# A change to a kernel

A Trainium2 kernel in raw Bass. Each change is traced through the code before it is run; then its result is given, and at the end why.

## The inputs

From the reference program:

~~~python
kernel_name = 'mk_recurrent_d1_jaxref_r8_d6ab42'
_drawn_inputs = setup_inputs
def setup_inputs(seed: int=0):
    np.random.seed(seed)
    _w = jnp.asarray
    def _L0_attn_setup():
        import jax, jax.numpy as jnp
        import numpy as np
        B, L, D, DIN, S, R, K = (2, 128, 128, 256, 16, 64, 4)
        key = jax.random.key(seed)
        ks = jax.random.split(key, 8)
        f = lambda k, sh, sc: jax.random.normal(k, sh, jnp.float32) * sc
        return {'x': f(ks[0], (B, L, D), 1.0), 'norm_w': jnp.ones((D,), jnp.float32), 'W_in': f(ks[1], (D, 2 * DIN), D ** (-0.5)), 'conv_w': f(ks[2], (DIN, 1, K), 0.5), 'conv_b': jnp.zeros((DIN,), jnp.float32), 'W_x': f(ks[3], (DIN, R + 2 * S), DIN ** (-0.5)), 'W_dt': f(ks[4], (R, DIN), R ** (-0.5)), 'b_dt': f(ks[5], (DIN,), 0.1), 'A_log': jnp.log(jnp.broadcast_to(jnp.arange(1, S + 1, dtype=jnp.float32), (DIN, S))), 'D_skip': jnp.ones((DIN,), jnp.float32), 'W_out': f(ks[6], (DIN, D), DIN ** (-0.5))}
    _L0_attn_in = _L0_attn_setup()
    def _L0_ffn_setup():
        import jax, jax.numpy as jnp
        import numpy as np
        E = 8
        D = 128
        H = 256
        TOP_K = 2
        key = jax.random.key(seed)
        k_x, k_g, k_w1, k_w2 = jax.random.split(key, 4)
        B, S = (4, 256)
        inp = {'input': jax.random.normal(k_x, (B, S, D), dtype=jnp.float32), 'Wg': jax.random.normal(k_g, (D, E), dtype=jnp.float32) * 0.02, 'W1': jax.random.normal(k_w1, (E, D, H), dtype=jnp.float32) * 0.02, 'b1': jnp.zeros((E, H), dtype=jnp.float32), 'W2': jax.random.normal(k_w2, (E, H, D), dtype=jnp.float32) * 0.02, 'b2': jnp.zeros((E, D), dtype=jnp.float32)}
        return inp
    _L0_ffn_in = _L0_ffn_setup()
    _d = {'L0_attn_x': _L0_attn_in['x'], 'L0_attn_norm_w': _L0_attn_in['norm_w'], 'L0_attn_W_in': _L0_attn_in['W_in'], 'L0_attn_conv_w': _L0_attn_in['conv_w'], 'L0_attn_conv_b': _L0_attn_in['conv_b'], 'L0_attn_W_x': _L0_attn_in['W_x'], 'L0_attn_W_dt': _L0_attn_in['W_dt'], 'L0_attn_b_dt': _L0_attn_in['b_dt'], 'L0_attn_A_log': _L0_attn_in['A_log'], 'L0_attn_D_skip': _L0_attn_in['D_skip'], 'L0_attn_W_out': _L0_attn_in['W_out'], 'L0_ffn_Wg': _L0_ffn_in['Wg'], 'L0_ffn_W1': _L0_ffn_in['W1'], 'L0_ffn_b1': _L0_ffn_in['b1'], 'L0_ffn_W2': _L0_ffn_in['W2'], 'L0_ffn_b2': _L0_ffn_in['b2']}
    _x0 = _d['L0_attn_x']
    _d['L0_attn_x'] = jax.random.normal(jax.random.fold_in(jax.random.key(seed), 1), (8, 256, 128), dtype=_x0.dtype)
    del _x0
    return _d
def setup_inputs(seed=0):
    import zlib
    import numpy as np
    out = dict(_drawn_inputs(seed))
    spreads = {'L0_attn_norm_w': (1.0, 0.6),
     'L0_attn_conv_b': (0.0, 0.8),
     'L0_attn_D_skip': (1.0, 0.6),
     'L0_ffn_b1': (0.0, 0.77),
     'L0_ffn_b2': (0.0, 0.1)}
    factors = {'L0_attn_W_dt': 4.717, 'L0_attn_b_dt': 8.0, 'L0_attn_A_log': 8.0}
    for name, (base, spread) in spreads.items():
        noise = np.random.default_rng([zlib.crc32(name.encode()), seed]).standard_normal(out[name].shape)
        drawn = base * np.exp(spread * noise) if base else spread * noise
        out[name] = jnp.asarray(drawn.astype(out[name].dtype))
    for name, factor in factors.items():
        out[name] = (out[name] * factor).astype(out[name].dtype)
    return out
~~~

## The kernel

This version passes the check below. Parts that the changes do not touch are left out, as marked.

~~~python
from contextlib import ExitStack
import concourse.bass as bass
from concourse import mybir
ALU = mybir.AluOpType
ACT = mybir.ActivationFunctionType
AX = mybir.AxisListType
F32 = mybir.dt.float32
BF16 = mybir.dt.bfloat16
P = 128
BATCH, SEQ, D = 8, 256, 128
DIN, STATES, RANK, TAPS = 256, 16, 64, 4
EXPERTS, HID = 8, 256
TOP = 2
PADS = EXPERTS - TOP
EPS = 1e-5
TOK = BATCH * SEQ
CH = 512
BPC = CH // SEQ
TPC = CH // P
CHUNKS = TOK // CH
TILES = TOK // P
NORM = [range(0, TPC // 2), range(TPC // 2, TPC), range(TPC, TILES)]
DB = DIN // P
GROUP = 4
GD = P // GROUP
QUADS = STATES // GROUP
BLOCKS = DIN // GD
PAIRS = BLOCKS // 2
PER_CHUNK = QUADS * PAIRS
PER_HALF = PER_CHUNK // DB
HALF_PAIRS = PAIRS // DB
UNITS = CHUNKS * PER_CHUNK
HALF = 2 * PER_CHUNK
DEC_RING, HS_RING, HC_RING, YSC_RING = 4, 3, 4, 2
HB = HID // P
PAD = TAPS - 1
FAR = 1.0e28
V_B1, V_BDT, V_CB, V_DS, V_NW, V_END = 0, 16, 18, 20, 22, 23
PRE_JOBS = ["tr", "xc0", "xc1", "dt", "tn", "v0", "v1", "B0", "e0", "e1", "B1"]
FIRST = [(0, 0), (1, 0), (0, 1), (1, 1), (2, 0), (2, 1), (3, 0), (3, 1)]
EARLY = {
    0: ["gl", "m1b", "m0b", "z1"], 1: ["m0a", "z0"], 3: ["m1a"], 9: ["gs"], 10: ["gb"],
}
TABLE = [{
    1: ["tr"], 3: ["xc1"], 4: ["xc0"], 6: ["z1"], 9: ["z0"], 11: ["y0"], 12: ["dt"], 13: ["tn"],
# ... lines 46 to 63 left out
STEPS = [{
# ... lines 65 to 78 left out
START = {
    "second": [0], "gate": [1, 2, 2, 2, 3, 3, 4, 4, 4, 4, 5, 5, 8], "gate_e": [0], "gate_p": [7], "third": [9],
}
AHEAD = [2, 9, 4, 3, 4, 2, 2, 4, 0, 2, 2, 1, 2, 3, 1, 3, 0, 3, 5, 1, 3, 3, 2, 3, 4, 3, 2, 2, 2, 2, 2, 3]
LEAD = 3
LAG = 7
DVE_EXPERTS = [13, 31]
AUX = 3
FIRST_B = 2
FIRST_SUM = 9
BUSY = {"row": 14, "tr": 2, "xc1": 2}
THIRDS, PIECE = 3, CH * STATES // P
OWN = {"o"} | {f"{a}{i}" for a in "e" for i in range(2)} | {f"y{e}" for e in range(EXPERTS)} | {f"m{e}{b}" for e in range(EXPERTS) for b in "ab"}
SLOTS = {n: [(j, 0) for j in EARLY[n]] for n in EARLY}
for c in range(CHUNKS):
    for n, jobs in TABLE[c].items():
        SLOTS.setdefault(HALF * c + n, []).extend((j, c if j in OWN else c + 1) for job in jobs
# ... lines 96 to 98 left out
SLOTS = {n: SLOTS[n] for n in sorted(SLOTS)}
PRE = [("B", int(j[1])) if j[0] == "B" else (j, 0) for j in PRE_JOBS]
JOBS = PRE + [(j, k) for n in SLOTS for j, k in SLOTS[n] if j[-1] != "<"]
STARTED = {(j[:-1], k) for n in SLOTS for j, k in SLOTS[n] if j[-1] == "<"}
def place(n):
    k, b = n // PER_CHUNK, n // PER_HALF % DB
    if n < PER_HALF:
        return k, *FIRST[n]
    return k, n // HALF_PAIRS % QUADS, HALF_PAIRS * b + n % HALF_PAIRS
def by_dve(job, k):
    return job in ("gl", "o") or (job, k) in (("xc0", 0), ("B", 0)) or job[0] == "y" and EXPERTS * k + int(job[1]) in DVE_EXPERTS
def at_slot(n):
    m, r = divmod(n, 2 * HALF_PAIRS)
    scans = (1, 3) if m == 0 else (2, 3)
    return r in scans, HALF_PAIRS * m + (r // 2 if m == 0 else r % 2)
END_SLOT = max(max(SLOTS), CHUNKS * HALF + LAG)
GATE_STEPS = 6
GATE_POOL = 2
def steps_at(n, name):
    found = [(0, i) for i, m in enumerate(START.get(name, [])) if m == n]
    for c in range(CHUNKS):
        found += [(c + 1, i) for i, m in enumerate(STEPS[c].get(name, [])) if HALF * c + m == n]
    return found
def mamba_moe(nc, x, norm_w, W_in, conv_w, conv_b, W_x, W_dt, b_dt, A_log, D_skip, W_out,
              Wg, W1, b1, W2, b2, out):
    with ExitStack() as ctx:
        def sb(name, shape, dt=F32):
            return ctx.enter_context(nc.sbuf_tensor(name, shape, dt))
        def sem(name):
            return ctx.enter_context(nc.semaphore(name))
# ... lines 129 to 157 left out
        cols = sb("cols", [P, V_END])
        alog = sb("alog", [P, BLOCKS, QUADS, GROUP])
        negA = sb("negA", [P, BLOCKS, QUADS])
        ident = sb("ident", [P, P])
# ... lines 162 to 164 left out
        rsel = sb("rsel", [P, GD])
# ... lines 166 to 187 left out
        hs = sb("hs", [P, HS_RING, 2, CH])
        hc = sb("hc", [P, HC_RING, 2, CH])
        taps = hc[:, 0].rearrange("p a b -> p (a b)").rearrange("p (d k) -> p d k", k=TAPS)
        B_first = hc[:, HC_RING - 1]
        hT = sb("hT", [P, 2, HB, CH])
        ysc = sb("ysc", [P, YSC_RING, CH])
        rows = ysc[0:V_END, 0, 0:P]
        csel = ysc[:, YSC_RING - 1, 0:2 * P].rearrange("p (q i d) -> p q i d", q=2, i=GROUP)
        bc_rows = nc.dram_tensor("bc_rows", [CHUNKS, 2 * STATES, CH], F32, kind="Internal").ap()
        def banks(name, n):
            return ctx.enter_context(nc.psum_tensor(name, [P, n, CH], F32))
        pdbu = banks("pdbu", 4)
        py = banks("py", 1)
        px = [banks(f"px{i}", 1)[:, 0, :] for i in range(AUX)]
        x_in = [sem("x_first"), sem("x_second"), sem("x_rest")]
        w_rows, w_in, w_tap, w_proj, w_moe = sem("w_rows"), sem("w_in"), sem("w_tap"), sem("w_proj"), sem("w_moe")
        w_rows_soft, w_row, w_alog = sem("w_rows_soft"), sem("w_row"), sem("w_alog")
        consts = sem("consts")
        setup, tapped, selected = sem("setup"), sem("tapped"), sem("selected")
        rows_half, tr_half, xr_half = sem("rows_half"), sem("tr_half"), sem("xr_half")
        u_spread, u_copied = sem("u_spread"), sem("u_copied")
        vec_t, vec_c, expA, negated = sem("vec_t"), sem("vec_c"), sem("expA"), sem("negated")
        ln_mv, ln_ve, ln_rstd, ln_xn = sem("ln_mv"), sem("ln_ve"), sem("ln_rstd"), sem("ln_xn")
        ln_st, off_done = sem("ln_st"), sem("off_done")
        rms_me, rms_r, rms_xr = sem("rms_me"), sem("rms_r"), sem("rms_xr")
        silu_done, sz_done = sem("silu_done"), sem("sz_done")
        conv_step, silu_first = sem("conv_step"), sem("silu_first")
        last_sg_done, base_done, last_done = sem("last_sg_done"), sem("base_done"), sem("last_done")
        acc_added = sem("acc_added")
        b_in, third_step, third_done = sem("b_in"), sem("third_step"), sem("third_done")
        third_set, third_in = sem("third_set"), [sem(f"third_in{i}") for i in range(2)]
        c_out, c_in = sem("c_out"), [sem(f"c_in{i}") for i in range(2)]
        rep_in, rep_soft = [sem(f"rep_in{i}") for i in range(PAIRS)], sem("rep_soft")
        u_done, far_done, first_done = sem("u_done"), sem("far_done"), sem("first_done")
        padded = sem("padded")
        gate_exp, gate_step, gate_pool = sem("gate_exp"), sem("gate_step"), sem("gate_pool")
        filled = sem("filled")
        act_emptied, dve_emptied = sem("act_emptied"), sem("dve_emptied")
        decay_done, dbu_done, scan_done, hc_done = sem("decay_done"), sem("dbu_done"), sem("scan_done"), sem("hc_done")
        hc_last = sem("hc_last")
        tap_done, convolved = sem("tap_done"), sem("convolved")
        reduced = sem("reduced")
        yg_done, yg_half = sem("yg_done"), sem("yg_half")
        half_emptied, half_filled = sem("half_emptied"), sem("half_filled")
        g_done, sg_done, o_done, stored = sem("g_done"), sem("sg_done"), sem("o_done"), sem("stored")
        N_REP = 16 * 2 * GROUP
        N_SETUP, N_SELECTED = 3, QUADS + DB + 1
        N_ROWS, N_SOFT, N_PROJ, N_MOE = 2, 3, 3, 3 + TPC
        xv_dram = x.rearrange("b (h p) d -> p (b h) d", p=P)
        ov_dram = out.rearrange("b (h p) d -> p (b h) d", p=P)
        order_a = [job for job in JOBS if not by_dve(*job) and (job[0] != "B" or job[1] < FIRST_B)]
        order_v = [job for job in JOBS if by_dve(*job)]
        def bank_of(job, k):
            return px[JOBS.index((job, k)) % AUX]
        def wait_filled(eng, job, k):
            eng.wait_ge(filled, JOBS.index((job, k)) + 1)
        def tap(t):
            return xi[:, t - 1, :] if t < TAPS - 1 else xr[:, :, :].rearrange("p t d -> p (t d)")
        def wait_emptied(eng, job, k):
            if job == "B" and k >= FIRST_B:
                eng.wait_ge(dbu_done, HALF_PAIRS * (k + 1))
            elif by_dve(job, k):
                eng.wait_ge(dve_emptied, order_v.index((job, k)) + 1)
            else:
                eng.wait_ge(act_emptied, order_a.index((job, k)) + 1)
        def wait_silu(eng, kind, k, b):
            if kind == "z":
                eng.wait_ge(sz_done, DB * k + b + 1)
            elif k == 0:
                eng.wait_ge(silu_first, 1) if b == 0 else wait_emptied(eng, "xc1", 0)
            else:
                eng.wait_ge(silu_done, DB * (k - 1) + b + 1)
        def wait_all_emptied(eng, jobs, k):
            wait_emptied(eng, max(jobs, key=lambda job: JOBS.index((job, k))), k)
        pool_experts = [(k, e) for k in range(CHUNKS) for e in range(EXPERTS) if not by_dve(f"y{e}", k)]
        def wait_added(eng, k, e):
            if e < 0:
                wait_emptied(eng, "gb", k)
            elif by_dve(f"y{e}", k):
                wait_emptied(eng, f"y{e}", k)
            else:
                eng.wait_ge(acc_added, pool_experts.index((k, e)) + 1)
        def wait_replicas(eng, k, pair):
            if (k, pair) == (0, 0):
                wait_emptied(eng, "e1", 0)
            elif (k, pair) == (0, 1):
                eng.wait_ge(rep_in[1], N_REP // 2)
                eng.wait_ge(rep_soft, N_REP // 2)
            else:
                eng.wait_ge(rep_in[pair], N_REP * (k + (pair > 1)) + (N_REP // 2 if pair == 1 else 0))
        def decays(n):
            return 2 * n
        def replicas(eng, q, soft=False):
            b, r = divmod(q * GD, P)
            for i in range(GROUP):
                eng.dma_start(rep[GD * i:GD * (i + 1), q], dt_u[r:r + GD, b])\
                    .then_inc(rep_soft if soft else rep_in[q // 2], 16)
        block = ctx.enter_context(nc.Block())
        @block.sync
        def _(sp):
            sp.dma_start(x_sb[:, 0, 0:TPC // 2], xv_dram[:, 0:TPC // 2, :]).then_inc(x_in[0], 16)
            sp.dma_start(win[:, :], W_in[:, :]).then_inc(w_in, 16)
            sp.dma_start(rows[V_NW:V_NW + 1, :], norm_w.rearrange("(b p) -> b p", p=P)).then_inc(w_rows, 16)
            sp.dma_start(rows[V_B1:V_B1 + 16, :], b1.rearrange("e (b p) -> (e b) p", p=P)).then_inc(w_rows, 16)
            sp.dma_start(wx[:, :, :], W_x.rearrange("(b p) n -> p b n", p=P)).then_inc(w_proj, 16)
            sp.dma_start(wdt[0:RANK, :], W_dt[:, :]).then_inc(w_proj, 16)
            for i in range(GROUP):
                sp.dma_start(alog[GD * i:GD * (i + 1)].rearrange("p q j s -> p q (j s)"),
                             A_log.rearrange("(q d) s -> d q s", d=GD)).then_inc(w_alog, 16)
            sp.dma_start(x_sb[:, 1:CHUNKS], xv_dram[:, TPC:TILES, :].rearrange("p (c t) d -> p c t d", t=TPC))\
                .then_inc(x_in[2], 16)
            sp.dma_start(wg[:, :], Wg[:, :]).then_inc(w_proj, 16)
            sp.dma_start(w1[:, :, :], W1.rearrange("e d h -> d e h")).then_inc(w_moe, 16)
            sp.dma_start(w2[:, :, :, :], W2.rearrange("e (b p) d -> p e b d", p=P)).then_inc(w_moe, 16)
            sp.dma_start(wout[:, :, :], W_out.rearrange("(b p) n -> p b n", p=P)).then_inc(w_moe, 16)
            sp.wait_ge(consts, 2)
            for i in range(TPC):
                sp.dma_start(b2d[i * EXPERTS:(i + 1) * EXPERTS, i, :], b2[:, :]).then_inc(w_moe, 16)
            def fetch_rows(k):
                wait_emptied(sp, "dt", k)
                sp.dma_start(bc_rows[k], dtp[RANK:RANK + 2 * STATES, :]).then_inc(c_out, 16)
            def repeat_C(k):
                if k > 0:
                    fetch_rows(k)
                sp.wait_ge(c_out, 16 * (k + 1))
                if k >= 2:
                    sp.wait_ge(hc_done, PER_CHUNK * (k - 1))
                for i in range(GROUP):
                    sp.dma_start(Ct[GD * i:GD * (i + 1), k % 2],
                                 bc_rows[k, STATES:].rearrange("(j s) t -> s j t", s=GROUP)[i].partition_broadcast(GD))\
                        .then_inc(c_in[k % 2], 16)
            def repeat_dt_u(k, pair):
                sp.wait_ge(far_done, DB * k + pair // HALF_PAIRS + 1)
                if k > 0:
                    b = pair // HALF_PAIRS
                    free = PER_CHUNK * (k - 1) + PER_HALF * (b + 1) - HALF_PAIRS + pair % HALF_PAIRS + 1
                    sp.wait_ge(decay_done, decays(free))
                    sp.wait_ge(dbu_done, free)
                for q in (2 * pair, 2 * pair + 1):
                    if (k, q) != (0, 3):
                        replicas(sp, q)
            def fold_B(k):
                if k > 0:
                    sp.wait_ge(third_done, k)
                sp.dma_start(Bt[:, :], bc_rows[k, 0:STATES].rearrange("r (s t) -> (r s) t", t=PIECE)).then_inc(b_in, 16)
            def unfold_thirds(k):
                sp.wait_ge(third_done, k + 1)
                if k >= 2:
                    wait_filled(sp, "B", DB * QUADS * (k - 1) - 1)
                for c in range(THIRDS):
                    sp.dma_start(thirds[STATES * c:STATES * (c + 1), k % 2, :].rearrange("r (s t) -> r s t", t=PIECE),
                                 split[:, c, :]).then_inc(third_in[k % 2], 16)
# ... lines 340 to 362 left out
        def times_C(eng, n):
            k, j, _ = place(n)
            eng.wait_ge(scan_done, n + 1)
            if n % PER_CHUNK == 0:
                eng.wait_ge(c_in[k % 2], 16 * GROUP * (k // 2 + 1))
            if n >= HC_RING:
                eng.wait_ge(reduced, (n - HC_RING) // 2 + 1)
            eng.tensor_tensor(hc[:, n % HC_RING], hs[:, n % HS_RING], Ct[:, k % 2, j:j + 1, :].to_broadcast([P, 2, CH]),
                              ALU.mult).then_inc(hc_last if n == UNITS - 1 else hc_done, 1)
        def times_dt(eng, k, b):
            wait_emptied(eng, f"v{b}", k)
            wait_silu(eng, "xc", k, b)
            eng.tensor_tensor(dt_u[:, b, 1, :], dt_u[:, b, 0, :], xc[:, k % 2, b], ALU.mult).then_inc(u_done, 1)
        def set_far(eng, k, b):
            eng.wait_ge(u_done, DB * k + b + 1)
            eng.memset(dt_u[:, b, 0, 0:CH:SEQ], FAR).then_inc(far_done, 1)
        @block.gpsimd
        def _(pool):
            pool.memset(ident[:, :], 0.0).then_inc(consts, 1)
            pool.memset(b2d[:, :, :], 0.0).then_inc(consts, 1)
            pool.memset(mhalf[:, :], -0.5).then_inc(consts, 1)
            pool.wait_ge(consts, 3)
            pool.affine_select(out=ident[:, :], in_=ident[:, :], compare_op=ALU.not_equal, fill=1.0,
                               base=0, pattern=[[-1, P]], channel_multiplier=1).then_inc(consts, 1)
            pool.dma_start(rows[V_CB:V_CB + 2, :], conv_b.rearrange("(b p) -> b p", p=P)).then_inc(w_rows_soft, 16)
            pool.dma_start(rows[V_BDT:V_BDT + 2, :], b_dt.rearrange("(b p) -> b p", p=P)).then_inc(w_rows_soft, 16)
            pool.dma_start(rows[V_DS:V_DS + 2, :], D_skip.rearrange("(b p) -> b p", p=P)).then_inc(w_rows_soft, 16)
            pool.memset(gex[:, :, EXPERTS:], -1.0).then_inc(padded, 1)
            pool.memset(gtop[:, :, TOP:], -1.0).then_inc(padded, 1)
            def first_roots():
                for g in range(2):
                    t = slice(NORM[g].start, NORM[g].stop)
                    pool.wait_ge(ln_mv, g + 1)
                    pool.tensor_scalar(me[:, t], mv[:, t, 1], 1.0 + EPS, EPS * EPS, ALU.mult, ALU.add).then_inc(rms_me, 1)
                    pool.wait_ge(rms_me, g + 1)
                    pool.wait_ge(consts, 3)
                    pool.tensor_tensor(rr[:, t], me[:, t], mhalf[:, t], ALU.pow).then_inc(rms_r, 1)
                pool.tensor_scalar(ve[:, 0:TPC], mv[:, 0:TPC, 1], 1.0, EPS, ALU.mult, ALU.add).then_inc(ln_ve, 1)
                pool.wait_ge(ln_ve, 1)
                pool.tensor_tensor(rstd[:, 0:TPC], ve[:, 0:TPC], mhalf[:, 0:TPC], ALU.pow).then_inc(ln_rstd, 1)
                pool.tensor_scalar(me[:, 0:TPC], mv[:, 0:TPC, 0], -1.0, None, ALU.mult).then_inc(rms_me, 1)
                pool.wait_ge(rms_me, 3)
                pool.wait_ge(ln_rstd, 1)
                pool.tensor_tensor(off_n[:, 0:TPC], me[:, 0:TPC], rstd[:, 0:TPC], ALU.mult).then_inc(off_done, 1)
            def selectors():
                pool.wait_ge(consts, 4)
                for q in range(2):
                    pool.tensor_copy(csel[:, q], ident[:, None, q * GD:(q + 1) * GD].to_broadcast([P, GROUP, GD]))\
                        .then_inc(setup, 1)
                for j in range(QUADS):
                    at = RANK + GROUP * j
                    pool.tensor_copy(sel[:, j], ident[:, at:at + GROUP, None].to_broadcast([P, GROUP, GD]))\
                        .then_inc(selected, 1)
                pool.wait_ge(vec_c, 1)
                for b in range(DB):
                    pool.tensor_scalar(skip[:, b, :], ident[:, :], cols[:, V_DS + b:V_DS + b + 1], None, ALU.mult)\
                        .then_inc(selected, 1)
            def third_selectors():
                pool.tensor_tensor(tri[:, :], ident[:, 0:STATES], ident[:, STATES:2 * STATES], ALU.add).then_inc(third_set, 1)
                pool.wait_ge(third_set, 1)
                pool.tensor_tensor(tri[:, :], tri[:, :], ident[:, 2 * STATES:3 * STATES], ALU.add).then_inc(third_set, 1)
                pool.wait_ge(third_set, 2)
                for j in range(QUADS):
                    pool.tensor_copy(tsel[:, j], tri[:, GROUP * j:GROUP * (j + 1), None].to_broadcast([P, GROUP, GD]))\
                        .then_inc(third_set, 1)
            def split_B(k):
                pool.wait_ge(b_in, 16 * (k + 1))
                if k > 0:
                    pool.wait_ge(third_in[(k - 1) % 2], 16 * THIRDS * ((k - 1) // 2 + 1))
                pool.tensor_copy(split[:, 0, :], Bt[:, :]).then_inc(third_step, 1)
                pool.wait_ge(third_step, 3 * k + 1)
                pool.tensor_tensor(Bt[:, :], Bt[:, :], split[:, 0, :], ALU.subtract).then_inc(third_step, 1)
                pool.wait_ge(third_step, 3 * k + 2)
                pool.tensor_copy(split[:, 1, :], Bt[:, :]).then_inc(third_step, 1)
                pool.wait_ge(third_step, 3 * k + 3)
                pool.tensor_tensor(split[:, 2, :], Bt[:, :], split[:, 1, :], ALU.subtract).then_inc(third_done, 1)
# ... lines 439 to 454 left out
            def finish(c):
                pool.wait_ge(g_done, c + 1)
                wait_emptied(pool, "o", c)
                pool.tensor_tensor(s_sb[:, c, :], s_sb[:, c, :], acc[:, c % 2, :], ALU.mult).then_inc(sg_done, 1)
                pool.wait_ge(sg_done, c + 1)
                pool.tensor_tensor(s_sb[:, c, :], s_sb[:, c, :],
                                   x_sb[:, c].rearrange("p t d -> p (t d)"), ALU.add).then_inc(o_done, 1)
            def gate_scores(k):
                pool.wait_ge(gate_step, GATE_STEPS * (k + 1))
                pool.tensor_tensor(gw[:, :, :], gex[:, :, 0:EXPERTS], grest[:, :, 0:EXPERTS], ALU.subtract)\
                    .then_inc(gate_pool, 1)
                pool.wait_ge(gate_pool, GATE_POOL * k + 1)
                pool.tensor_tensor(score[:, k % 2], gw[:, :, :], grs[:, :, None].to_broadcast([P, TPC, EXPERTS]), ALU.mult)\
                    .then_inc(gate_pool, 1)
            def add_tap(k, t):
                sums = xv[:, 1, :].rearrange("p (b t) -> p b t", b=BPC)
                if t < TAPS - 1:
                    pool.wait_ge(tap_done, (TAPS - 1) * (k - 1) + t + 1)
                else:
                    wait_emptied(pool, "xc1", k)
                if t > 1:
                    pool.wait_ge(convolved, (TAPS - 1) * (k - 1) + t - 1)
                pool.tensor_tensor(sums[:, :, t:], sums[:, :, t:], tap(t).rearrange("p (b t) -> p b t", b=BPC)[:, :, 0:SEQ - t],
                                   ALU.add).then_inc(convolved, 1)
            def add_expert(k, e):
                wait_added(pool, k, e - 1)
                wait_emptied(pool, f"y{e}", k)
                pool.tensor_tensor(acc[:, k % 2, :], acc[:, k % 2, :], ysc[:, pool_experts.index((k, e)) % YSC_RING, :],
                                   ALU.add).then_inc(acc_added, 1)
# ... lines 484 to 510 left out
            for h in range(2):
# ... lines 512 to 514 left out
                pool.tensor_tensor(s_sb[:, k, t], s_sb[:, k, t],
                                   x_sb[:, k].rearrange("p t d -> p (t d)")[:, t], ALU.add).then_inc(base_done, 1)
        @block.scalar
        def _(act):
            act.dma_start(x_sb[:, 0, TPC // 2:TPC], xv_dram[:, TPC // 2:TPC, :]).then_inc(x_in[1], 16)
            act.dma_start(hc[:, 0].rearrange("p a b -> p (a b)"),
                          conv_w.rearrange("d a k -> (a d k)").partition_broadcast(P)).then_inc(w_row, 16)
            act.dma_start(cw[:, :, :], conv_w.rearrange("(b p) a k -> p b (a k)", p=P)).then_inc(w_tap, 16)
            act.preload_act_table_set("exp_and_others")
            act.wait_ge(vec_t, 1)
            act.activation(cols[:, :], pdbu[:, 2, 0:V_END], ACT.Copy).then_inc(vec_c, 1)
            act.wait_ge(vec_c, 1)
            def decay(n, i):
                k, j, pair = place(n)
                if j == 0 and i == 0:
                    wait_replicas(act, k, pair)
                if n >= DEC_RING:
                    act.wait_ge(scan_done, n - DEC_RING + 1)
                q = 2 * pair + i
                act.activation(dec[:, n % DEC_RING, i, :], rep[:, q, 0, :], ACT.Exp, scale=negA[:, q, j:j + 1])\
                    .then_inc(decay_done, 1)
            def silu_of_experts(k):
                wait_added(act, k, EXPERTS - 1)
                act.activation(acc[:, k % 2, :], acc[:, k % 2, :], ACT.Silu).then_inc(g_done, 1)
# ... lines 539 to 553 left out
            def normalise(k):
                act.wait_ge(off_done, 3 if k else 1)
                for i in range(TPC):
                    t = TPC * k + i
                    last = act.activation(xn[:, k, i, :], x_sb[:, k, i, :], ACT.Identity, scale=rstd[:, t:t + 1],
                                          bias=off_n[:, t:t + 1])
                last.then_inc(ln_xn, 1)
            def scale_rows(k):
                act.wait_ge(off_done, 3)
                for i in range(TPC):
                    t = TPC * k + i
                    last = act.activation(xr[:, i, :], x_sb[:, k, i, :], ACT.Identity, scale=rr[:, t:t + 1],
                                          bias=off_r[:, t:t + 1])
                last.then_inc(rms_xr, 1)
            order = []
            def empty(job, k):
# ... lines 570 to 608 left out
                elif job == "dt":
                    if k > 0:
                        act.wait_ge(c_out, 16 * k)
                        wait_filled(act, "B", QUADS - 1)
                    ins = act.activation(dtp[0:RANK + 2 * STATES, :], src[0:RANK + 2 * STATES, :], ACT.Copy)
                elif job in ("v0", "v1"):
                    b = int(job[1])
                    for pair in range(b * HALF_PAIRS, (b + 1) * HALF_PAIRS) if k > 0 else ():
                        wait_replicas(act, k - 1, pair)
                    ins = act.activation(dt_u[:, b, 0, :], src[:, :], ACT.Softplus, bias=cols[:, V_BDT + b:V_BDT + b + 1])
                elif job in ("e0", "e1"):
                    i = int(job[1])
                    act.wait_ge(negated, GROUP)
                    act.activation(dec[:, 0, i, :], src[:, :], ACT.Exp, scale=negA[:, i, 0:1]).then_inc(decay_done, 1)
                    act.activation(dec[:, 1, i, :], src[:, :], ACT.Exp, scale=negA[:, i, 1:2]).then_inc(decay_done, 1)
                    ins = act.activation(rep[:, i, 0, :], src[:, :], ACT.Copy)
                elif job == "B":
                    ins = act.activation(B_first[:, k, :], src[:, :], ACT.Copy)
                elif job == "gs":
                    ins = act.activation(sT[:, :], src[0:TPC * EXPERTS, 0:P], ACT.Copy)
# ... lines 629 to 652 left out
            def gate_e(k):
                wait_emptied(act, "gl", k)
                act.wait_ge(padded, 1)
                if k > 0:
                    act.wait_ge(gate_pool, GATE_POOL * k)
                act.activation(gex[:, :, 0:EXPERTS], glc[:, :, :], ACT.Exp).then_inc(gate_exp, 1)
            for job, k in PRE:
                if job == "xc0":
                    normalise(0)
                    act.wait_ge(w_alog, 16 * GROUP)
                    act.activation(alog[:, :, :, :], alog[:, :, :, :], ACT.Exp).then_inc(expA, 1)
                    act.preload_act_table_set("silu_and_others")
                empty(job, k)
                if job == "xc0":
                    wait_emptied(act, "xc0", 0)
                    act.activation(xc[:, 0, 0], xv[:, 0], ACT.Silu).then_inc(silu_first, 1)
                if job == "e1":
                    act.wait_ge(dbu_done, 1)
                    act.activation(rep[:, 0:2, 1, :], pdbu[:, 2:4, :], ACT.Copy).then_inc(u_copied, 1)
            for n in range(2, LEAD):
                for i in range(2):
# ... lines 674 to 694 left out
        def _(dve):
# ... lines 696 to 698 left out
            def stats(g):
                dve.wait_ge(x_in[g], 16)
                for i in NORM[g]:
                    last = dve.bn_stats(st[:, i, :], x_sb[:, i // TPC, i % TPC, :])
                last.then_inc(ln_st, 1)
                dve.wait_ge(ln_st, g + 1)
                for i in NORM[g]:
                    last = dve.bn_aggr(mv[:, i, :], st[:, i, :])
                last.then_inc(ln_mv, 1)
            def scale_rows(g):
                dve.wait_ge(ln_mv, g + 1)
                dve.wait_ge(rms_r, g + 1)
                for i in NORM[g]:
                    last = dve.tensor_scalar(xr[:, i, :], x_sb[:, 0, i, :], mv[:, i, 0:1], rr[:, i:i + 1],
                                             ALU.subtract, ALU.mult)
                last.then_inc(rms_xr if g == 1 else rows_half, 1)
            def weigh_taps(b):
                for t in range(TAPS):
                    dve.tensor_tensor(wtap[:, t, b * P:(b + 1) * P], win[:, b * P:(b + 1) * P],
                                      taps[:, b * P:(b + 1) * P, t], ALU.mult).then_inc(tapped, 1)
# ... lines 719 to 729 left out
            dve.wait_ge(w_tap, 16)
            dve.wait_ge(vec_c, 1)
            dve.tensor_scalar(x0, src, cw[:, 0, TAPS - 1:TAPS], cols[:, V_CB:V_CB + 1], ALU.mult, ALU.add)\
                .then_inc(conv_step, 1)
            for t in range(1, TAPS):
                dve.wait_ge(conv_step, t)
                ins = dve.scalar_tensor_tensor(x0[:, :, t:], src[:, :, 0:SEQ - t], cw[:, 0, TAPS - 1 - t:TAPS - t],
                                               x0[:, :, t:], ALU.mult, ALU.add)
                ins.then_inc(*((conv_step, 1) if t < TAPS - 1 else (dve_emptied, 1)))
            weigh_taps(0)
            stats(2)
            dve.wait_ge(consts, 4)
            dve.tensor_reduce(rsel[:, :], ident[:, :].rearrange("p (i d) -> p d i", i=GROUP), AX.X, ALU.add)\
                .then_inc(selected, 1)
            dve.wait_ge(expA, 1)
            for i in range(GROUP):
                s = slice(GD * i, GD * (i + 1))
                dve.tensor_scalar(negA[s], alog[s, :, :, i], -1.0, None, ALU.mult).then_inc(negated, 1)
            def gate(k):
                done = GATE_STEPS * k
                src = bank_of("gl", k)[:, 0:TPC * EXPERTS].rearrange("p (t e) -> p t e", e=EXPERTS)
                wide = [P, TPC, EXPERTS]
                wait_filled(dve, "gl", k)
                dve.tensor_reduce(gmx[:, :], src, AX.X, ALU.max).then_inc(gate_step, 1)
                yield
                order.append(("gl", k))
                dve.wait_ge(gate_step, done + 1)
                dve.tensor_tensor(glc[:, :, :], src, gmx[:, :, None].to_broadcast(wide), ALU.subtract)\
                    .then_inc(dve_emptied, 1)
                yield
                dve.wait_ge(gate_exp, k + 1)
                for i in range(TPC):
                    ins = dve.max(gvs[:, i, :], gex[:, i, 0:EXPERTS])
                    if i == TPC - 1:
                        ins.then_inc(gate_step, 1)
                    yield
                dve.wait_ge(gate_step, done + 2)
                dve.wait_ge(padded, 2)
                dve.tensor_reduce(gtop[:, :, 0:TOP], gvs[:, :, 0:TOP, None], AX.X, ALU.add).then_inc(gate_step, 1)
                yield
                dve.tensor_reduce(gs2[:, :], gvs[:, :, 0:TOP], AX.X, ALU.add).then_inc(gate_step, 1)
                yield
                dve.wait_ge(gate_step, done + 4)
                dve.reciprocal(grs[:, :], gs2[:, :]).then_inc(gate_step, 1)
                yield
                for i in range(TPC):
                    ins = dve.match_replace(grest[:, i, :], gtop[:, i, :], gex[:, i, :], 0.0)
                    if i == TPC - 1:
                        ins.then_inc(gate_step, 1)
                    yield
            def times_B(n):
# ... lines 781 to 788 left out
                if m < FIRST_B:
                    wait_emptied(dve, "B", m)
                    B = B_first[:, m, :]
                else:
                    wait_filled(dve, "B", m)
                    B = bank_of("B", m)
# ... lines 795 to 797 left out
            def first_unit(i):
                dve.wait_ge(u_spread, i + 1)
                wait_emptied(dve, "B", 0)
                dve.tensor_tensor(pdbu[:, i, :], pdbu[:, 2 + i, :], B_first[:, 0, :], ALU.mult).then_inc(first_done if i == 0 else dbu_done, 1)
                dve.wait_ge(*((first_done if i == 0 else dbu_done), 1))
                dve.wait_ge(decay_done, 2 * i + 1)
                ins = dve.tensor_tensor_scan(hs[:, 0, i, :], dec[:, 0, i, :], pdbu[:, i, :], 0.0, ALU.mult, ALU.add)
                if i == 1:
                    ins.then_inc(scan_done, 1)
# ... lines 807 to 819 left out
            def times_C_last():
                n = UNITS - 1
                k, j, _ = place(n)
                dve.wait_ge(scan_done, n + 1)
                dve.wait_ge(reduced, (n - HC_RING) // 2 + 1)
                for h in range(2):
                    t = slice(h * CH // 2, (h + 1) * CH // 2)
                    dve.tensor_tensor(hc[:, n % HC_RING, :, t], pdbu[:, 0:2, t],
                                      Ct[:, k % 2, j:j + 1, t].to_broadcast([P, 2, CH // 2]), ALU.mult).then_inc(hc_last, 1)
            def gate_y(k, b):
                if (k, b) == (CHUNKS - 1, DB - 1):
                    dve.wait_ge(reduced, UNITS // 2)
                    wait_silu(dve, "z", k, b)
                    for h in range(2):
                        t = slice(h * CH // 2, (h + 1) * CH // 2)
                        dve.tensor_tensor(sz[:, k % 2, b, t], py[:, 0, t], sz[:, k % 2, b, t], ALU.mult)\
                            .then_inc(yg_half if h == 0 else yg_done, 1)
                    return
                dve.wait_ge(reduced, (PER_CHUNK * k + PER_HALF * (b + 1)) // 2)
                wait_silu(dve, "z", k, b)
                dve.tensor_tensor(sz[:, k % 2, b], py[:, 0, :], sz[:, k % 2, b], ALU.mult).then_inc(yg_done, 1)
# ... lines 841 to 869 left out
                for i in range(TPC):
                    t = slice(i * D, (i + 1) * D)
                    last = dve.scalar_tensor_tensor(acc[:, k % 2, t], src[:, t], score[:, k % 2, i, e:e + 1],
                                                    acc[:, k % 2, t], ALU.mult, ALU.add)
                last.then_inc(dve_emptied, 1)
            times_dt(dve, 0, 0)
            set_far(dve, 0, 0)
            order.append(("B", 0))
            wait_filled(dve, "B", 0)
            dve.tensor_copy(B_first[:, 0, :], bank_of("B", 0)[:, :]).then_inc(dve_emptied, 1)
            gates = [gate(k) for k in range(CHUNKS)]
            for n in range(END_SLOT + 2):
                if n < 2 * UNITS:
# ... lines 883 to 900 left out
        def _(pe):
            pe.wait_ge(consts, 4)
            def keep_busy(count):
                for _ in range(count):
                    pe.matmul(pdbu[:, 3, 0:P], ident[:, :], ident[:, :], start=True, stop=True)
            keep_busy(BUSY["row"])
            pe.wait_ge(w_rows, 16 * N_ROWS)
            pe.wait_ge(w_rows_soft, 16 * N_SOFT)
            pe.transpose(pdbu[:, 2, 0:V_END], rows[:, :], ident[0:V_END, 0:V_END]).then_inc(vec_t, 1)
            def skip_xc(k, b):
                wait_silu(pe, "xc", k, b)
                if DB * k + b > 0:
                    pe.wait_ge(yg_done, DB * k + b)
                pe.matmul(py[:, 0, :], skip[:, b, :], xc[:, k % 2, b, :], start=True, stop=False)
            def reduce(m):
# ... lines 916 to 935 left out
            def spread_u(i):
                pe.wait_ge(u_done, 1)
                pe.matmul(pdbu[:, 2 + i, :], copies(i), dt_u[GD * i:GD * (i + 1), 0, 1, :], start=True, stop=True)\
                    .then_inc(u_spread, 1)
            def copies(q):
                return csel[GD * q:GD * (q + 1), q].rearrange("p i d -> p (i d)")
            def fill(job, k):
# ... lines 943 to 956 left out
                    for g in range(2):
                        pe.wait_ge((rows_half, rms_xr)[g], 1)
                        for i in NORM[g]:
                            last = pe.transpose((dst, py[:, 0])[g][:, i * P:(i + 1) * P], xr[:, i, :], ident[:, :])
                        if g == 0:
                            last.then_inc(tr_half, 1)
                elif job == "tr":
                    pe.wait_ge(rms_xr, k + 1)
                    for i in range(TPC):
                        last = pe.transpose(dst[:, i * P:(i + 1) * P], xr[:, i, :], ident[:, :])
                elif job in ("z0", "z1"):
                    wait_emptied(pe, "tr", k)
                    if k == 0:
                        pe.wait_ge(w_in, 16)
                    o = DIN + int(job[1]) * P
                    last = pe.matmul(dst[:, :], win[:, o:o + P], xrT[:, :, PAD:PAD + SEQ], start=True, stop=True)
# ... lines 973 to 1009 left out
                elif job == "B" and k < QUADS:
                    if k < FIRST_B:
                        pe.wait_ge(selected, N_SELECTED)
                        wait_emptied(pe, "dt", 0)
                    last = pe.matmul(dst[:, :], sel[:, k].rearrange("p s d -> p (s d)"), dtp[:, :], start=True, stop=True)
                elif job == "B":
                    chunk = k // (DB * QUADS)
                    pe.wait_ge(third_set, 2 + QUADS)
                    pe.wait_ge(third_in[chunk % 2], 16 * THIRDS * (chunk // 2 + 1))
                    last = pe.matmul(dst[:, :], tsel[0:THIRDS * STATES, k % QUADS].rearrange("p s d -> p (s d)"),
                                     thirds[0:THIRDS * STATES, chunk % 2, :], start=True, stop=True)
                elif job in ("e0", "e1"):
                    pe.wait_ge(setup, N_SETUP + 2)
                    pe.wait_ge(far_done, 1)
                    q = int(job[1])
                    last = pe.matmul(dst[:, :], copies(q), dt_u[GD * q:GD * (q + 1), 0, 0, :], start=True, stop=True)
                elif job == "gs":
                    pe.wait_ge(gate_pool, GATE_POOL * (k + 1))
                    last = pe.transpose(dst[0:TPC * EXPERTS, 0:P], score[:, k % 2].rearrange("p t e -> p (t e)"),
                                        ident[:, :])
                elif job == "gb":
                    wait_emptied(pe, "gs", k)
                    if k == 0:
                        pe.wait_ge(w_moe, 16 * N_MOE)
                    last = pe.matmul(dst[:, :], sT[:, :], b2d[:, :, :].rearrange("e t d -> e (t d)"), start=True, stop=True)
                elif job[0] == "m":
# ... lines 1036 to 1065 left out
                                             start=b + i == 0, stop=(b, i) == (DB - 1, TPC - 1))
                if not started:
                    last.then_inc(filled, 1)
            for job, k in PRE:
                fill(job, k)
                keep_busy(BUSY.get(job, 0))
                if job == "e1":
                    spread_u(0)
                    spread_u(1)
            for n in range(END_SLOT + 1):
                if n == FIRST_SUM:
                    reduce(1)
                elif (n - LAG) % 4 == 0 and 2 <= (n - LAG) // 4 < UNITS // 2:
# ... lines 1079 to 1081 left out
_INS = ["L0_attn_x", "L0_attn_norm_w", "L0_attn_W_in", "L0_attn_conv_w", "L0_attn_conv_b", "L0_attn_W_x",
        "L0_attn_W_dt", "L0_attn_b_dt", "L0_attn_A_log", "L0_attn_D_skip", "L0_attn_W_out",
        "L0_ffn_Wg", "L0_ffn_W1", "L0_ffn_b1", "L0_ffn_W2", "L0_ffn_b2"]
def kernel(**inputs):
# ... lines 1086 to 1090 left out
    for name in _INS:
        a = np.ascontiguousarray(inputs[name])
        arrays[f"in_{name}"] = a
        args.append(nc.dram_tensor(f"in_{name}", a.shape, mybir.dt.from_np(a.dtype), kind="ExternalInput").ap())
    args.append(nc.dram_tensor("out_0", (BATCH, SEQ, D), F32, kind="ExternalOutput").ap())
# ... lines 1096 to 1099 left out
~~~

## The check

Each version is built for the chip and then run in the instruction-level simulator with its race detector on. The run must end, and the outputs must be finite and agree with the reference within bounds. A version can fail by a data race, a semaphore race, a deadlock, NaN or inf, wrong values, a read of memory that it has not written, or a refusal by the build. The simulator fills memory that was never written with NaN and refuses most reads of bytes that still belong to an earlier tile.

## Change 1, to the kernel above

~~~diff
--- before.py
+++ after.py
@@ -35,8 +35,8 @@
 HB = HID // P
 PAD = TAPS - 1
 FAR = 1.0e28
-V_B1, V_BDT, V_CB, V_DS, V_NW, V_END = 0, 16, 18, 20, 22, 23
-PRE_JOBS = ["tr", "xc0", "xc1", "dt", "tn", "v0", "v1", "B0", "e0", "e1", "B1"]
+V_NW, V_CB, V_BDT, V_DS, V_B1, V_END = 0, 1, 3, 5, 7, 23
+PRE_JOBS = ["tr", "xc0", "xc1", "dt", "tn", "v0", "v1", "e0", "e1", "B0", "B1"]
 FIRST = [(0, 0), (1, 0), (0, 1), (1, 1), (2, 0), (2, 1), (3, 0), (3, 1)]
 EARLY = {
     0: ["gl", "m1b", "m0b", "z1"], 1: ["m0a", "z0"], 3: ["m1a"], 9: ["gs"], 10: ["gb"],
@@ -86,7 +86,7 @@
 AUX = 3
 FIRST_B = 2
 FIRST_SUM = 9
-BUSY = {"row": 14, "tr": 2, "xc1": 2}
+BUSY = {"row": 11, "tr": 2, "xc1": 2}
 THIRDS, PIECE = 3, CH * STATES // P
 OWN = {"o"} | {f"{a}{i}" for a in "e" for i in range(2)} | {f"y{e}" for e in range(EXPERTS)} | {f"m{e}{b}" for e in range(EXPERTS) for b in "ab"}
 SLOTS = {n: [(j, 0) for j in EARLY[n]] for n in EARLY}
@@ -191,7 +191,8 @@
         B_first = hc[:, HC_RING - 1]
         hT = sb("hT", [P, 2, HB, CH])
         ysc = sb("ysc", [P, YSC_RING, CH])
-        rows = ysc[0:V_END, 0, 0:P]
+        front = ysc[0:V_BDT, 0, 0:P]
+        back = ysc[GD:GD + V_END - V_BDT, 0, 0:P]
         csel = ysc[:, YSC_RING - 1, 0:2 * P].rearrange("p (q i d) -> p q i d", q=2, i=GROUP)
         bc_rows = nc.dram_tensor("bc_rows", [CHUNKS, 2 * STATES, CH], F32, kind="Internal").ap()
         def banks(name, n):
@@ -200,10 +201,10 @@
         py = banks("py", 1)
         px = [banks(f"px{i}", 1)[:, 0, :] for i in range(AUX)]
         x_in = [sem("x_first"), sem("x_second"), sem("x_rest")]
-        w_rows, w_in, w_tap, w_proj, w_moe = sem("w_rows"), sem("w_in"), sem("w_tap"), sem("w_proj"), sem("w_moe")
+        w_front, w_rows, w_in, w_tap, w_proj, w_moe = sem("w_front"), sem("w_rows"), sem("w_in"), sem("w_tap"), sem("w_proj"), sem("w_moe")
         w_rows_soft, w_row, w_alog = sem("w_rows_soft"), sem("w_row"), sem("w_alog")
         consts = sem("consts")
-        setup, tapped, selected = sem("setup"), sem("tapped"), sem("selected")
+        setup, tapped, selected, rsel_set = sem("setup"), sem("tapped"), sem("selected"), sem("rsel_set")
         rows_half, tr_half, xr_half = sem("rows_half"), sem("tr_half"), sem("xr_half")
         u_spread, u_copied = sem("u_spread"), sem("u_copied")
         vec_t, vec_c, expA, negated = sem("vec_t"), sem("vec_c"), sem("expA"), sem("negated")
@@ -218,7 +219,7 @@
         third_set, third_in = sem("third_set"), [sem(f"third_in{i}") for i in range(2)]
         c_out, c_in = sem("c_out"), [sem(f"c_in{i}") for i in range(2)]
         rep_in, rep_soft = [sem(f"rep_in{i}") for i in range(PAIRS)], sem("rep_soft")
-        u_done, far_done, first_done = sem("u_done"), sem("far_done"), sem("first_done")
+        u_done, far_done, e_far, first_done = sem("u_done"), sem("far_done"), sem("e_far"), sem("first_done")
         padded = sem("padded")
         gate_exp, gate_step, gate_pool = sem("gate_exp"), sem("gate_step"), sem("gate_pool")
         filled = sem("filled")
@@ -232,7 +233,7 @@
         g_done, sg_done, o_done, stored = sem("g_done"), sem("sg_done"), sem("o_done"), sem("stored")
         N_REP = 16 * 2 * GROUP
         N_SETUP, N_SELECTED = 3, QUADS + DB + 1
-        N_ROWS, N_SOFT, N_PROJ, N_MOE = 2, 3, 3, 3 + TPC
+        N_FRONT, N_ROWS, N_SOFT, N_PROJ, N_MOE = 2, 1, 2, 3, 3 + TPC
         xv_dram = x.rearrange("b (h p) d -> p (b h) d", p=P)
         ov_dram = out.rearrange("b (h p) d -> p (b h) d", p=P)
         order_a = [job for job in JOBS if not by_dve(*job) and (job[0] != "B" or job[1] < FIRST_B)]
@@ -286,9 +287,10 @@
         @block.sync
         def _(sp):
             sp.dma_start(x_sb[:, 0, 0:TPC // 2], xv_dram[:, 0:TPC // 2, :]).then_inc(x_in[0], 16)
+            sp.dma_start(front[V_NW:V_NW + 1, :], norm_w.rearrange("(b p) -> b p", p=P)).then_inc(w_front, 16)
             sp.dma_start(win[:, :], W_in[:, :]).then_inc(w_in, 16)
-            sp.dma_start(rows[V_NW:V_NW + 1, :], norm_w.rearrange("(b p) -> b p", p=P)).then_inc(w_rows, 16)
-            sp.dma_start(rows[V_B1:V_B1 + 16, :], b1.rearrange("e (b p) -> (e b) p", p=P)).then_inc(w_rows, 16)
+            sp.dma_start(front[V_CB:V_CB + 2, :], conv_b.rearrange("(b p) -> b p", p=P)).then_inc(w_front, 16)
+            sp.dma_start(back[V_B1 - V_BDT:, :], b1.rearrange("e (b p) -> (e b) p", p=P)).then_inc(w_rows, 16)
             sp.dma_start(wx[:, :, :], W_x.rearrange("(b p) n -> p b n", p=P)).then_inc(w_proj, 16)
             sp.dma_start(wdt[0:RANK, :], W_dt[:, :]).then_inc(w_proj, 16)
             for i in range(GROUP):
@@ -384,9 +386,9 @@
             pool.wait_ge(consts, 3)
             pool.affine_select(out=ident[:, :], in_=ident[:, :], compare_op=ALU.not_equal, fill=1.0,
                                base=0, pattern=[[-1, P]], channel_multiplier=1).then_inc(consts, 1)
-            pool.dma_start(rows[V_CB:V_CB + 2, :], conv_b.rearrange("(b p) -> b p", p=P)).then_inc(w_rows_soft, 16)
-            pool.dma_start(rows[V_BDT:V_BDT + 2, :], b_dt.rearrange("(b p) -> b p", p=P)).then_inc(w_rows_soft, 16)
-            pool.dma_start(rows[V_DS:V_DS + 2, :], D_skip.rearrange("(b p) -> b p", p=P)).then_inc(w_rows_soft, 16)
+            pool.dma_start(back[0:2, :], b_dt.rearrange("(b p) -> b p", p=P)).then_inc(w_rows_soft, 16)
+            pool.dma_start(back[V_DS - V_BDT:V_DS - V_BDT + 2, :], D_skip.rearrange("(b p) -> b p", p=P))\
+                .then_inc(w_rows_soft, 16)
             pool.memset(gex[:, :, EXPERTS:], -1.0).then_inc(padded, 1)
             pool.memset(gtop[:, :, TOP:], -1.0).then_inc(padded, 1)
             def first_roots():
@@ -413,7 +415,18 @@
                     at = RANK + GROUP * j
                     pool.tensor_copy(sel[:, j], ident[:, at:at + GROUP, None].to_broadcast([P, GROUP, GD]))\
                         .then_inc(selected, 1)
-                pool.wait_ge(vec_c, 1)
+                pool.tensor_tensor(rsel[:, :], ident[:, 0:GD], ident[:, GD:2 * GD], ALU.add).then_inc(rsel_set, 1)
+                for i in range(2, GROUP):
+                    pool.wait_ge(rsel_set, i - 1)
+                    pool.tensor_tensor(rsel[:, :], rsel[:, :], ident[:, GD * i:GD * (i + 1)], ALU.add)\
+                        .then_inc(rsel_set if i < GROUP - 1 else selected, 1)
+                pool.wait_ge(expA, 1)
+                pool.wait_ge(selected, QUADS + 1)
+                for i in range(GROUP):
+                    s = slice(GD * i, GD * (i + 1))
+                    pool.tensor_scalar(negA[s], alog[s, :, :, i], -1.0, None, ALU.mult).then_inc(negated, 1)
+                pool.wait_ge(vec_c, 2)
+                pool.wait_ge(negated, GROUP)
                 for b in range(DB):
                     pool.tensor_scalar(skip[:, b, :], ident[:, :], cols[:, V_DS + b:V_DS + b + 1], None, ALU.mult)\
                         .then_inc(selected, 1)
@@ -522,7 +535,7 @@
             act.dma_start(cw[:, :, :], conv_w.rearrange("(b p) a k -> p b (a k)", p=P)).then_inc(w_tap, 16)
             act.preload_act_table_set("exp_and_others")
             act.wait_ge(vec_t, 1)
-            act.activation(cols[:, :], pdbu[:, 2, 0:V_END], ACT.Copy).then_inc(vec_c, 1)
+            act.activation(cols[:, 0:V_BDT], pdbu[:, 2, 0:V_BDT], ACT.Copy).then_inc(vec_c, 1)
             act.wait_ge(vec_c, 1)
             def decay(n, i):
                 k, j, pair = place(n)
@@ -619,6 +632,7 @@
                 elif job in ("e0", "e1"):
                     i = int(job[1])
                     act.wait_ge(negated, GROUP)
+                    act.wait_ge(e_far, i + 1)
                     act.activation(dec[:, 0, i, :], src[:, :], ACT.Exp, scale=negA[:, i, 0:1]).then_inc(decay_done, 1)
                     act.activation(dec[:, 1, i, :], src[:, :], ACT.Exp, scale=negA[:, i, 1:2]).then_inc(decay_done, 1)
                     ins = act.activation(rep[:, i, 0, :], src[:, :], ACT.Copy)
@@ -659,6 +673,9 @@
             for job, k in PRE:
                 if job == "xc0":
                     normalise(0)
+                    act.wait_ge(vec_t, 2)
+                    act.activation(cols[:, V_BDT:], pdbu[:, 2, V_BDT:V_END], ACT.Copy).then_inc(vec_c, 1)
+                    act.wait_ge(vec_c, 2)
                     act.wait_ge(w_alog, 16 * GROUP)
                     act.activation(alog[:, :, :, :], alog[:, :, :, :], ACT.Exp).then_inc(expA, 1)
                     act.preload_act_table_set("silu_and_others")
@@ -738,13 +755,6 @@
                 ins.then_inc(*((conv_step, 1) if t < TAPS - 1 else (dve_emptied, 1)))
             weigh_taps(0)
             stats(2)
-            dve.wait_ge(consts, 4)
-            dve.tensor_reduce(rsel[:, :], ident[:, :].rearrange("p (i d) -> p d i", i=GROUP), AX.X, ALU.add)\
-                .then_inc(selected, 1)
-            dve.wait_ge(expA, 1)
-            for i in range(GROUP):
-                s = slice(GD * i, GD * (i + 1))
-                dve.tensor_scalar(negA[s], alog[s, :, :, i], -1.0, None, ALU.mult).then_inc(negated, 1)
             def gate(k):
                 done = GATE_STEPS * k
                 src = bank_of("gl", k)[:, 0:TPC * EXPERTS].rearrange("p (t e) -> p t e", e=EXPERTS)
@@ -873,6 +883,9 @@
                                                     acc[:, k % 2, t], ALU.mult, ALU.add)
                 last.then_inc(dve_emptied, 1)
             times_dt(dve, 0, 0)
+            for i in range(2):
+                wait_filled(dve, f"e{i}", 0)
+                dve.memset(bank_of(f"e{i}", 0)[:, 0:CH:SEQ], FAR).then_inc(e_far, 1)
             set_far(dve, 0, 0)
             order.append(("B", 0))
             wait_filled(dve, "B", 0)
@@ -904,9 +917,15 @@
                 for _ in range(count):
                     pe.matmul(pdbu[:, 3, 0:P], ident[:, :], ident[:, :], start=True, stop=True)
             keep_busy(BUSY["row"])
-            pe.wait_ge(w_rows, 16 * N_ROWS)
-            pe.wait_ge(w_rows_soft, 16 * N_SOFT)
-            pe.transpose(pdbu[:, 2, 0:V_END], rows[:, :], ident[0:V_END, 0:V_END]).then_inc(vec_t, 1)
+            def columns(of):
+                if of == "front":
+                    pe.wait_ge(w_front, 16 * N_FRONT)
+                    pe.transpose(pdbu[:, 2, 0:V_BDT], front[:, :], ident[0:V_BDT, 0:V_BDT]).then_inc(vec_t, 1)
+                else:
+                    pe.wait_ge(w_rows, 16 * N_ROWS)
+                    pe.wait_ge(w_rows_soft, 16 * N_SOFT)
+                    to = GD + V_END - V_BDT
+                    pe.transpose(pdbu[:, 2, V_BDT:V_END], back[:, :], ident[GD:to, GD:to]).then_inc(vec_t, 1)
             def skip_xc(k, b):
                 wait_silu(pe, "xc", k, b)
                 if DB * k + b > 0:
@@ -960,6 +979,7 @@
                             last = pe.transpose((dst, py[:, 0])[g][:, i * P:(i + 1) * P], xr[:, i, :], ident[:, :])
                         if g == 0:
                             last.then_inc(tr_half, 1)
+                            columns("front")
                 elif job == "tr":
                     pe.wait_ge(rms_xr, k + 1)
                     for i in range(TPC):
@@ -1020,7 +1040,7 @@
                                      thirds[0:THIRDS * STATES, chunk % 2, :], start=True, stop=True)
                 elif job in ("e0", "e1"):
                     pe.wait_ge(setup, N_SETUP + 2)
-                    pe.wait_ge(far_done, 1)
+                    wait_emptied(pe, "v0", 0)
                     q = int(job[1])
                     last = pe.matmul(dst[:, :], copies(q), dt_u[GD * q:GD * (q + 1), 0, 0, :], start=True, stop=True)
                 elif job == "gs":
@@ -1069,7 +1089,9 @@
             for job, k in PRE:
                 fill(job, k)
                 keep_busy(BUSY.get(job, 0))
-                if job == "e1":
+                if job == "xc0":
+                    columns("back")
+                if (job, k) == ("B", 0):
                     spread_u(0)
                     spread_u(1)
             for n in range(END_SLOT + 1):
~~~

### Trace

1. The diff, in order.
   - Column layout: `V_NW`=0, `V_CB`=1, `V_BDT`=3, `V_DS`=5, `V_B1`=7, `V_END`=23. `PRE_JOBS` puts e0, e1 before B0. `BUSY["row"]` goes 14 to 11.
   - `rows` becomes `front` (ysc partitions 0-2) and `back` (partitions 32-51).
   - New semaphores `w_front`, `rsel_set`, `e_far`; `N_FRONT`=2, `N_ROWS`=1, `N_SOFT`=2.
   - sync and gpsimd DMAs are re-aimed; conv_b moves to sync.
   - `selectors` on gpsimd gains rsel and negA and waits `vec_c` 2.
   - scalar copies cols 0:3, later 3:23, and waits `e_far`.
   - vector loses rsel/negA and gains memsets of the e banks.
   - tensor splits the transpose into `columns("front")` and `columns("back")`; e0/e1 wait v0 emptied, not `far_done`; `spread_u` follows B0.

2. Layout. norm_w fills front[0:1] and conv_b front[1:3], so 3 of 3 rows. b_dt fills back[0:2], D_skip back[2:4], b1 `back[V_B1 - V_BDT:]` = back[4:20], 16 rows. All 20 rows are written. Transposed, back row r lands in column 3+r: b_dt at 3, D_skip at 5, b1 at 7, matching the constants. Waits: `w_front` 32 from two DMAs, `w_rows` 16 from one, `w_rows_soft` 32 from two, each the full total, so no partial count can satisfy them.

3. Operand legality of the back transpose. `back` starts at partition 32 and so does `ident[32:52, 32:52]`: K=20 within one row group, and output is [128, 20] at column 3 of pdbu bank 2, byte 12, a multiple of 4. The Trainium skill's TensorE page wants start partitions at 0/32/64/96; 32 fits. Front is K=3 from partition 0.

4. Does the back transpose hit bank 2 while scalar still reads columns 0:3? Scalar issues that copy first and then `act.wait_ge(vec_c, 1)` before any empty. The back transpose follows `fill("xc0", 0)`. Its own waits are left out, but it multiplies xrT, which comes from emptying tr; ("tr",0) is in `order_a`, emptied by scalar after that wait. Thus the read precedes, given that xc0 waits for its own input. `keep_busy` writes bank 3 only. The next writer of bank 2 is `spread_u(0)`, after e0's `wait_emptied(pe, "v0", 0)`; scalar empties v0 after `vec_c` 2. Also ordered.

5. Who reads cols early? Vector's convolution waits `vec_c` 1 and reads column `V_CB`=1, in the front copy. Scalar's `V_BDT` bias in v0 follows `act.wait_ge(vec_c, 2)`. Pool's `V_DS` read follows `vec_c` 2. The second copy writes columns 3-22, disjoint from vector's read.

6. Deadlock around the front transpose: it now follows the first half of tr, which waits `rows_half`. That needs `ln_mv` (vector stats) and `rms_r` (pool `first_roots`), neither behind `vec_t` in the printed code. Scalar waits `vec_t` 1 having issued its DMAs. For the second: scalar runs `normalise(0)` (`off_done` 1, from `first_roots`), then `vec_t` 2. Tensor reaches `columns("back")` after filling xc0, px bank 1 % 3 = 1, unused before. xc0's emptying is vector's, waiting `vec_c` 1. No cycle.

7. Pool: `selectors` now blocks on `expA`, which follows `normalise(0)` and so `first_roots`. Would calling selectors first close a cycle? The call order is in left-out lines. `first_roots` itself waits only `ln_mv`, consts and its own semaphores; with it called first everything proceeds. The printed definition order gives no sign of the reverse, but does not prove the call order.

8. Pool counts. `rsel_set`: first add makes 1; i=2 waits 1, makes 2; i=3 waits 2, increments `selected`. `selected`: 4 sel + 1 rsel = 5, matching `wait_ge(selected, QUADS + 1)`; the two skips follow the wait, giving 7 = `N_SELECTED`. rsel's value is the sum of four 32-column blocks of ident, identical to the old reduction. The same-engine chain has a semaphore between each dependent pair. negA waits `expA`; four increments meet `negated` 4. All operands are SBUF, so the no-PSUM rule for GpSimd holds. The removed vector waits were `consts` 4 and `expA`; vector's printed later reads touch neither ident nor alog.

9. Reordered jobs. Indices: tr0, xc0 1, xc1 2, dt 3, tn 4, v0 5, v1 6, e0 7, e1 8, B0 9, B1 10. Banks: e0 px1, e1 px2, B0 px0, B1 px1. Prior occupants tn, v0, v1, e0 are all scalar-emptied before or without needing the later job. `order_a` begins tr, xc1, dt, tn, v0, v1, e0, e1, B1, the order of scalar's PRE loop; `order_v` begins xc0, B0, as vector runs them. Whether fill waits on prior occupants is in left-out lines, whose generic form is unchanged.

10. e path. Tensor reads dt_u[:, 0, 0] unmasked after v0 emptied. Vector then does `wait_filled(dve, f"e{i}", 0)` (8, then 9) and memsets columns 0 and 256 of each bank with `FAR`, increments `e_far`. Scalar waits `e_far` i+1 before reading the bank, so tensor, vector and scalar take the bank in turn. The write is fp32 in PSUM, which vector may do. Contents match the old version: copied dt with FAR at sequence starts.

11. Does `set_far(dve, 0, 0)` overwrite dt_u under tensor's e reads? It comes after the loop that waits e1 filled, so both matmuls have completed. `times_dt` read dt_u earlier, and `set_far` waits `u_done` 1. `far_done` readers such as `repeat_dt_u` are still served.

12. Cycle after e1? Scalar empties e1, then waits `dbu_done` 1. Vector needs B0 filled, `u_spread`, and `decay_done` 1 and 3; scalar's e0 and e1 give 2 and 4 before its wait. Tensor's B0 waits `selected` 7 (pool, after `vec_c` 2), dt emptied, and v1's bank; all precede. `spread_u` waits `u_done` 1, issued by vector before the memsets. B1 in px1 needs e0 emptied, which happens before scalar blocks. Row tiles: e0 px1, e1 px2, spread_u banks 2 and 3, so no shared bank between neighbouring row tiles among these four matmuls. The chain completes.

13. Weighing. The riskiest new access is vector's memset in the e banks together with the later mask of dt_u; `wait_filled(dve, f"e{i}", 0)` and `act.wait_ge(e_far, i + 1)` close it. Residual doubt lies in the left-out pool call order and the fill waits. No printed line shows a fault; the forecast is a pass.

Verdict before the run: it passes the check (chance of passing: 85 in 100).

### Result

The version passed the check. It also gave the right result on a Trainium2 chip.

## Why change 1 passed

A near version failed with a data race:

~~~text
RaceCondition: Serialization hazard (Pool instruction with Q7 core 2 reading SBUF partitions 32-47 then Pool instruction with Q7 core 0 reading SBUF partitions 32-47): the earlier instruction is Pool instruction #30 and engine Pool is only synchronized with Pool instructions through #29 when the current instruction issues; two Q7 cores both reading, or both writing, the same 16 SBUF partitions at the same time can corrupt data and hang the Pool engine (seen on trn2 hardware). Make the Pool engine wait for the earlier instruction's completion before it issues the current one.
Earlier instruction:
[cut]
~~~

From that version to this one:

~~~diff
--- before.py
+++ after.py
@@ -422,8 +422,10 @@
                         .then_inc(rsel_set if i < GROUP - 1 else selected, 1)
                 pool.wait_ge(expA, 1)
+                pool.wait_ge(selected, QUADS + 1)
                 for i in range(GROUP):
                     s = slice(GD * i, GD * (i + 1))
                     pool.tensor_scalar(negA[s], alog[s, :, :, i], -1.0, None, ALU.mult).then_inc(negated, 1)
                 pool.wait_ge(vec_c, 2)
+                pool.wait_ge(negated, GROUP)
                 for b in range(DB):
                     pool.tensor_scalar(skip[:, b, :], ident[:, :], cols[:, V_DS + b:V_DS + b + 1], None, ALU.mult)\
~~~

The place that could most easily have broken is the block moved into `selectors` on Pool. The rsel adds use operands starting at partition 0. The four negA ops use `s = slice(GD * i, GD * (i + 1))`, so they start at 0, 32, 64 and 96. Q7 cores are counted from the operand's start partition: core 2 serves partitions 32-47 in an rsel add, core 0 serves them in the negA op with i=1.

The deciding rule comes from the message: two cores must not read, or write, the same 16 partitions unordered. The skill's GPSIMD page adds that consecutive Pool instructions are no barrier between cores; its own example is a read of another core's write.

`pool.wait_ge(selected, QUADS + 1)` closes this. Only the last rsel add brings `selected` to 5; the `rsel_set` waits cover the two adds before it, and `expA` comes from scalar. Without that wait the near version was synchronized through #29 but not #30. The cores in the message mean an operand from partition 0 and then one from partition 32; in the printed code these are the last rsel add, for which nothing waited, and negA i=1.

`pool.wait_ge(negated, GROUP)` guards the way back, from the shifted negA ops to `skip`, which starts at 0; dropping it alone is not run. In the kernel before the change negA ran on vector, so no printed Pool compute instruction shifted there.

The trace in hindsight. Step 8 decided the riskiest place: it counted `selected` to 5 and `negated` to 4 and found both waits met. It judged them by data dependence ("a semaphore between each dependent pair") and never saw that the negA ops start at 32, 64 and 96, so that other cores serve the same partitions; that is what both waits are for. Step 13 called the e-bank memset the riskiest access instead. Step 7 rested on the unprinted call order on Pool, and step 9 on the unprinted waits in `fill`. The pass settles both for this build: the run ended and no race was reported.

To carry over. When work moves onto Pool and its operands start at a different partition from the Pool instruction before or after, check for a wait on the earlier one's completion semaphore at each change of start, even where no data passes between them.
